# A change to a kernel

A Trainium2 kernel in Tile for eight cores. Each change is traced through the code before it is run; then its result is given, and at the end why.

## The inputs

From the reference program:

~~~python
kernel_name = 'mk_decoder_postln_d1_seqx_r4_506d6e'
~~~

The reference program's inputs, by name, type and shape, before any split over the cores:

~~~text
x: bfloat16 [32, 128, 256]
ctx_1024: bfloat16 [32, 128, 256]
L0_attn_W_xproj: bfloat16 [96, 256]
L0_attn_W_dt: bfloat16 [256, 64]
L0_attn_b_dt: bfloat16 [256]
L0_attn_A_log: bfloat16 [256, 16]
L0_xattn_Wq: bfloat16 [256, 256]
L0_xattn_Wk: bfloat16 [256, 256]
L0_xattn_Wv: bfloat16 [256, 256]
L0_xattn_Wo: bfloat16 [256, 256]
L0_xattn_ln_gamma: bfloat16 [256]
L0_xattn_ln_beta: bfloat16 [256]
L0_ffn_Wg: bfloat16 [256, 8]
L0_ffn_W1: bfloat16 [8, 256, 1024]
L0_ffn_b1: bfloat16 [8, 1024]
L0_ffn_W2: bfloat16 [8, 1024, 256]
L0_ffn_b2: bfloat16 [8, 256]
~~~

## The kernel

This version passes the check below.

~~~python
import contextlib
import itertools
import concourse.bass as bass
import concourse.tile as tile
from concourse import mybir
BF = mybir.dt.bfloat16
F32 = mybir.dt.float32
ALU = mybir.AluOpType
ACT = mybir.ActivationFunctionType
AX = mybir.AxisListType
ALL = ("core_a", "core_b", "hbm")
GROUPS = [list(range(8))]
P = 128
NB = 4
D = 256
NS = 16
NH = 16
NE = 8
FF = 1024
KTOP = 1024
EPS = 1e-5
def input_shard_spec():
    return {
        "x": (ALL, None, None),
        "ctx_1024": (ALL, None, None),
    }
def kernel(tc: tile.TileContext, ins: dict, outs: list) -> None:
    nc = tc.nc
    with contextlib.ExitStack() as st:
        build(tc, nc, ins, outs[0], st)
def build(tc, nc, ins, out, st):
    ET = mybir.EngineType
    pid = nc.sync.partition_id()
    pid_v = nc.vector.partition_id()
    cp = st.enter_context(tc.sbuf_pool(name="const", bufs=1))
    wp = st.enter_context(tc.sbuf_pool(name="work", bufs=2))
    sp = st.enter_context(tc.sbuf_pool(name="small", bufs=4))
    dp = st.enter_context(tc.tile_pool(name="dram", bufs=1, space=bass.MemoryType.DRAM))
    ps = st.enter_context(tc.psum_pool(name="ps", bufs=2))
    man = contextlib.ExitStack()
    man.enter_context(tc.manual_schedule(engines={ET.PE, ET.Activation, ET.DVE, ET.Pool, ET.SP}))
    def psum_dbx():
        return ps.tile([P, 512], F32, name="dbx", tag="dbx", bufs=3)
    def psum_y():
        return ps.tile([P, 256], F32, name="yacc", tag="yacc", bufs=1)
    def psum_big():
        return ps.tile([P, 512], F32, name="big", tag="big", bufs=3)
    def psum_sm(shape, dt=F32):
        return ps.tile(shape, dt, name="sm", tag="sm", bufs=1)
    ones = cp.tile([P, P], BF, name="ones")
    nc.vector.memset(ones[:], 1.0)
    ident = cp.tile([P, P], BF, name="ident")
    nc.gpsimd.affine_select(
        out=ident[:], in_=ones[:], compare_op=ALU.is_equal, fill=0.0, base=0, pattern=[[-1, P]], channel_multiplier=1
    )
    def transpose(dst, src, n):
        nc.tensor.transpose(dst, src, ident[0:n, 0:n])
    warm = ps.tile([P, P], F32, name="warm", tag="yacc", bufs=1)
    for _ in range(28):
        nc.tensor.matmul(warm[:], ones[:], ones[:], start=True, stop=True)
    x_g = [cp.tile([P, 2, D], BF, name=f"x_sb{g}") for g in range(2)]
    x_sb = [x_g[b // 2][:, b % 2] for b in range(NB)]
    xr = ins["x"][:].rearrange("b t d -> t b d")
    wx_n = cp.tile([96, D], BF, name="wx_n")
    nc.scalar.dma_start(out=wx_n[:], in_=ins["L0_attn_W_xproj"][:])
    nc.sync.dma_start(out=x_g[0][:], in_=xr[:, 0:2])
    wdt_n = cp.tile([P, 2, 64], BF, name="wdt_n")
    nc.scalar.dma_start(out=wdt_n[:], in_=ins["L0_attn_W_dt"][:].rearrange("(k p) r -> p k r", p=P))
    alog = cp.tile([P, 2, NS], BF, name="alog")
    nc.sync.dma_start(out=alog[:], in_=ins["L0_attn_A_log"][:].rearrange("(k p) n -> p k n", p=P))
    vec_n = cp.tile([6, P], BF, name="vec_n")
    nc.scalar.dma_start(out=vec_n[0:2, :], in_=ins["L0_attn_b_dt"][:].rearrange("(k p) -> k p", p=P))
    nc.scalar.dma_start(out=vec_n[2:4, :], in_=ins["L0_xattn_ln_gamma"][:].rearrange("(k p) -> k p", p=P))
    nc.scalar.dma_start(out=vec_n[4:6, :], in_=ins["L0_xattn_ln_beta"][:].rearrange("(k p) -> k p", p=P))
    nc.sync.dma_start(out=x_g[1][:], in_=xr[:, 2:4])
    c_sb = cp.tile([P, NB, D], BF, name="c_sb")
    nc.sync.dma_start(out=c_sb[:], in_=ins["ctx_1024"][:].rearrange("b t d -> t b d"))
    w_n = {}
    for nm in ("Wk", "Wv", "Wq", "Wo"):
        w_n[nm] = cp.tile([P, 2, D], BF, name="n_" + nm)
    def load_w(nm):
        nc.sync.dma_start(out=w_n[nm][:], in_=ins["L0_xattn_" + nm][:].rearrange("(k p) d -> p k d", p=P))
    negA = cp.tile([P, 2, NS], F32, name="negA")
    nc.scalar.activation(negA[:], alog[:], ACT.Exp)
    wxT = cp.tile([P, 2, 96], BF, name="wxT")
    t = psum_sm([P, 2, 96], BF)
    for k in range(2):
        transpose(t[:, k], wx_n[:, k * P : (k + 1) * P], 96)
    nc.vector.tensor_copy(wxT[:], t[:])
    xT = cp.tile([P, 2, NB, P], BF, name="xT")
    for g in range(2):
        t = psum_big()[:].bitcast(BF).rearrange("p (k b l) -> p k b l", k=4, b=2)[:, 0:2]
        for bb in range(2):
            for k in range(2):
                transpose(t[:, k, bb], x_sb[2 * g + bb][:, k * P : (k + 1) * P], P)
        nc.vector.tensor_copy(xT[:, :, 2 * g : 2 * g + 2], t)
    wdtT = cp.tile([64, 2, P], BF, name="wdtT")
    t = psum_sm([64, 2, P], BF)
    for k in range(2):
        transpose(t[:, k], wdt_n[:, k, :], P)
    nc.vector.tensor_copy(wdtT[:], t[:])
    vT_ps = psum_sm([P, 6], BF)
    transpose(vT_ps[:], vec_n[:], 6)
    vT = cp.tile([P, 6], F32, name="vT")
    nc.vector.tensor_copy(vT[:], vT_ps[:])
    xTf = xT[:].rearrange("p k b l -> p k (b l)")
    dtl = cp.tile([64, NB * P], BF, name="dtl")
    pl = psum_big()
    for k in range(2):
        nc.tensor.matmul(pl[0:64, :], wxT[:, k, 0:64], xTf[:, k, :], start=(k == 0), stop=(k == 1))
    nc.vector.tensor_copy(dtl[:], pl[0:64, :])
    pz = [psum_dbx(), psum_dbx()]
    delta_t = [cp.tile([P, NB, P], BF, name=f"delta{dt}") for dt in range(2)]
    delta = [[delta_t[dt][:, 2 * g : 2 * g + 2] for dt in range(2)] for g in range(2)]
    for dt in range(2):
        nc.tensor.matmul(pz[dt][:], wdtT[:, dt, :], dtl[:], start=True, stop=True)
        nc.scalar.activation(
            delta_t[dt][:].rearrange("p b l -> p (b l)"), pz[dt][:], ACT.Softplus, bias=vT[:, dt : dt + 1]
        )
    nc.scalar.preload_act_table_set("natural_log_exp_and_others")
    def act_e(*args, **kw):
        return nc.scalar.activation(*args, **kw).ins
    pb = psum_sm([P, NB, NS])
    for b in range(NB):
        for k in range(2):
            nc.tensor.matmul(pb[:, b, :], xT[:, k, b], wxT[:, k, 64:80], start=(k == 0), stop=(k == 1))
    b_tok = cp.tile([P, NB, NS], BF, name="b_tok")
    nc.vector.tensor_copy(b_tok[:], pb[:])
    pc = psum_big()
    for k in range(2):
        nc.tensor.matmul(pc[0:16, :], wxT[:, k, 80:96], xTf[:, k, :], start=(k == 0), stop=(k == 1))
    cT = cp.tile([16, NB, P], BF, name="cT")
    nc.vector.tensor_copy(cT[:].rearrange("n b l -> n (b l)"), pc[0:16, :])
    u = [cp.tile([P, D], BF, name=f"u{b}") for b in range(NB)]
    c_dram = dp.tile([NB, NS, P], BF, name="c_dram")
    bdiag = [[None] * 4 for _ in range(NB)]
    def make_u(b):
        t = psum_sm([P, D], BF)
        for dt in range(2):
            transpose(t[:, dt * P : (dt + 1) * P], delta[b // 2][dt][:, b % 2, :], P)
        nc.vector.tensor_tensor(u[b][:], t[:], x_sb[b], ALU.mult)
    def make_bdiag(b, c, eng):
        bd = wp.tile([P, 4, P], BF, name="bdiag", tag="bdiag", bufs=8)
        bsrc = b_tok[:, b, c * 4 : c * 4 + 4].unsqueeze(2).to_broadcast([P, 4, P])
        if eng is nc.gpsimd:
            nc.gpsimd.affine_select(
                out=bd[:], in_=bsrc, compare_op=ALU.is_equal, fill=0.0, base=0, pattern=[[0, 4], [-1, P]], channel_multiplier=1
            )
        else:
            eng.tensor_tensor(bd[:], ident[:].unsqueeze(1).to_broadcast([P, 4, P]), bsrc, ALU.mult)
        bdiag[b][c] = bd
    a_t = {}
    def make_a_tile(g, dt, c):
        a = cp.tile([P, 2, 4, P], BF, name="a", tag=f"a{dt}{c}")
        nc.gpsimd.memset(a[:, :, :, 0:1], 0.0)
        a_t[g, dt, c] = a
    def exp_a(g, dt, n):
        act_e(
            a_t[g, dt, n // 4][:, :, n % 4, 1:P],
            delta[g][dt][:, :, 1:P],
            ACT.Exp,
            scale=negA[:, dt, n : n + 1],
        )
    for dt in range(2):
        for c in range(4):
            make_a_tile(0, dt, c)
    nc.vector.tensor_scalar(negA[:], negA[:], -1.0, None, ALU.mult)
    make_u(0)
    make_bdiag(0, 0, nc.vector)
    for c in range(1, 4):
        make_bdiag(0, c, nc.gpsimd)
    for n in range(4):
        exp_a(0, 0, n)
    for b in range(1, NB):
        make_u(b)
    c_bc = []
    def load_cbc(b):
        cb = cp.tile([P, NS * P], BF, name="c_bc", tag="cbc", bufs=2)
        nc.sync.dma_start(
            out=cb[:], in_=c_dram[b].rearrange("n l -> (n l)").unsqueeze(0).to_broadcast([P, NS * P])
        )
        c_bc.append(cb)
    nc.sync.dma_start(out=c_dram[:].rearrange("b n l -> n b l"), in_=cT[:])
    load_w("Wk")
    load_cbc(0)
    load_w("Wv")
    load_w("Wq")
    load_cbc(1)
    load_w("Wo")
    wg = cp.tile([P, 2, NE], BF, name="wg")
    nc.sync.dma_start(out=wg[:], in_=ins["L0_ffn_Wg"][:].rearrange("(k p) e -> p k e", p=P))
    wgc = cp.tile([P, 2, 1], BF, name="wgc")
    nc.sync.dma_start(
        out=wgc[:], in_=ins["L0_ffn_Wg"][:].rearrange("(k p) e -> p k e", p=P)[:, :, bass.ds(pid, 1)]
    )
    b1_n = cp.tile([64, P], BF, name="b1_n")
    nc.sync.dma_start(out=b1_n[:], in_=ins["L0_ffn_b1"][:].rearrange("e (f p) -> (e f) p", p=P))
    b2_sb = cp.tile([NE, D], BF, name="b2_sb")
    nc.sync.dma_start(out=b2_sb[:], in_=ins["L0_ffn_b2"][:])
    w1 = []
    w2 = []
    for e in range(NE):
        t1 = cp.tile([P, 2, FF], BF, name=f"w1_{e}")
        nc.sync.dma_start(out=t1[:], in_=ins["L0_ffn_W1"][e].rearrange("(k p) f -> p k f", p=P))
        t2 = cp.tile([P, 8, D], BF, name=f"w2_{e}")
        nc.sync.dma_start(out=t2[:], in_=ins["L0_ffn_W2"][e].rearrange("(k p) d -> p k d", p=P))
        w1.append(t1)
        w2.append(t2)
        if e == 3:
            load_cbc(2)
    load_cbc(3)
    hm = cp.tile([P, 8], BF, name="hm")
    nc.gpsimd.affine_select(
        out=hm[:], in_=ones[:, 0:8], compare_op=ALU.is_ge, fill=0.0, base=0, pattern=[[-16, 8]], channel_multiplier=1
    )
    nc.gpsimd.affine_select(
        out=hm[:], in_=hm[:], compare_op=ALU.is_ge, fill=0.0, base=15, pattern=[[16, 8]], channel_multiplier=-1
    )
    qsc = cp.tile([P, 4], F32, name="qsc")
    nc.gpsimd.tensor_scalar(qsc[:], vT[:, 2:6], 0.25, None, ALU.mult)
    iota_p = cp.tile([P, 1], F32, name="iota_p")
    nc.gpsimd.iota(iota_p[:], pattern=[[0, 1]], base=0, channel_multiplier=1, allow_small_or_imprecise_dtypes=True)
    nhalf = cp.tile([P, 1], F32, name="nhalf")
    nc.gpsimd.memset(nhalf[:], -0.5)
    eps_t = cp.tile([P, 1], F32, name="eps_t")
    nc.gpsimd.memset(eps_t[:], EPS)
    last_exp = [None]
    def ln_stats(src, late=False):
        stt = sp.tile([P, 6], F32, name="bnst")
        nc.vector.bn_stats(stt[:], src)
        mv = sp.tile([P, 2], F32, name="bnmv")
        nc.vector.bn_aggr(mv[:], stt[:])
        rs = sp.tile([P, 2], F32, name="rstd")
        if late:
            nc.gpsimd.tensor_scalar(rs[:, 1:2], mv[:, 1:2], EPS, None, ALU.add)
            nc.gpsimd.tensor_tensor(rs[:, 0:1], rs[:, 1:2], nhalf[:], ALU.pow)
        else:
            act_e(rs[:, 1:2], mv[:, 1:2], ACT.Ln, bias=eps_t[:])
            last_exp[0] = act_e(rs[:, 0:1], rs[:, 1:2], ACT.Exp, scale=-0.5)
        return mv, rs
    def ln_nmr(mr):
        mv, rs = mr
        nm = sp.tile([P, 2], F32, name="nm")
        nc.scalar.activation(nm[:, 1:2], mv[:, 0:1], ACT.Copy, scale=-1.0)
        nc.scalar.activation(nm[:, 0:1], nm[:, 1:2], ACT.Copy, scale=rs[:, 0:1])
        return nm
    def ln_apply_act(dst, src, mr, nm):
        nc.scalar.activation(dst, src, ACT.Identity, scale=mr[1][:, 0:1], bias=nm[:, 0:1])
    def ln_apply(dst, src, mr):
        mv, rs = mr
        nc.vector.tensor_scalar(dst, src, mv[:, 0:1], rs[:, 0:1], ALU.subtract, ALU.mult)
    wT = {}
    def make_wT(nm):
        wT[nm] = cp.tile([P, 2, D], BF, name="T_" + nm)
        t = psum_big()[:].bitcast(BF).rearrange("p (k d) -> p k d", k=4)[:, 0:2]
        for ki in range(2):
            for ko in range(2):
                transpose(t[:, ki, ko * P : (ko + 1) * P], w_n[nm][:, ko, ki * P : (ki + 1) * P], P)
        nc.vector.tensor_copy(wT[nm][:], t)
    kmask = {}
    v_aug = {}
    def kv(b):
        t = psum_sm([P, 2, P], BF)
        for k in range(2):
            transpose(t[:, k], c_sb[:, b, k * P : (k + 1) * P], P)
        cTb = wp.tile([P, 2, P], BF, name="cTb")
        nc.scalar.copy(cTb[:], t[:])
        yield
        pk = psum_big()
        for k in range(2):
            nc.tensor.matmul(pk[:, 0:D], cTb[:, k], wT["Wk"][:, k], start=(k == 0), stop=(k == 1))
        for k in range(2):
            nc.tensor.matmul(pk[:, D : 2 * D], cTb[:, k], wT["Wv"][:, k], start=(k == 0), stop=(k == 1))
        yield
        mr = ln_stats(pk[:, 0:D])
        va = cp.tile([P, NH, 17], BF, name=f"vaug{b}")
        nc.gpsimd.memset(va[:, :, 16:17], 1.0)
        nc.vector.tensor_copy(va[:, :, 0:16], pk[:, D : 2 * D].rearrange("p (h d) -> p h d", h=NH))
        v_aug[b] = va
        yield
        kn = wp.tile([P, D], BF, name="kn")
        ln_apply(kn[:], pk[:, 0:D], mr)
        t = psum_sm([P, 2, P], BF)
        for k in range(2):
            transpose(t[:, k], kn[:, k * P : (k + 1) * P], P)
        kT = wp.tile([P, 2, P], BF, name="kT", bufs=2)
        if b < 2:
            yield
        for k in range(2):
            if b < 2:
                nc.vector.tensor_scalar(
                    kT[:, k], t[:, k], vT[:, 2 + k : 3 + k], vT[:, 4 + k : 5 + k], ALU.mult, ALU.add
                )
            else:
                nc.scalar.activation(
                    kT[:, k], t[:, k], ACT.Identity, scale=vT[:, 2 + k : 3 + k], bias=vT[:, 4 + k : 5 + k]
                )
        if b >= 2:
            yield
        km = cp.tile([P, 2, 8, P], BF, name="kmask", bufs=2)
        kmask[b] = km
        def mask_part(k, q):
            nc.gpsimd.tensor_tensor(
                km[:, k, q * 4 : q * 4 + 4],
                kT[:, k].unsqueeze(1).to_broadcast([P, 4, P]),
                hm[:, q * 4 : q * 4 + 4].unsqueeze(2).to_broadcast([P, 4, P]),
                ALU.mult,
            )
        mask_part(0, 0)
        mask_part(0, 1)
        yield
        mask_part(1, 0)
        mask_part(1, 1)
        yield
    negm = []
    for i in range(2):
        nm_t = cp.tile([P, P], BF, name=f"negm{i}")
        nc.gpsimd.memset(nm_t[:], 0.0)
        negm.append(nm_t)
    x2m12 = cp.tile([P, 2, D], BF, name="x2m12")
    x2m0 = cp.tile([P, D], BF, name="x2m0")
    x2m3 = cp.tile([P, D], BF, name="x2m3")
    x2m = [x2m0[:], x2m12[:, 0], x2m12[:, 1], x2m3[:]]
    xm = [cp.tile([P, 2, P], BF, name=f"xm{b}") for b in range(NB)]
    x2T = [cp.tile([P, 2, P], BF, name=f"x2T{b}") for b in range(NB)]
    pys = {}
    pd = {}
    def dbx(j):
        b, dt, ng = j // 8, (j % 8) // 4, j % 4
        pd[j] = psum_dbx()
        nc.tensor.matmul(
            pd[j][:],
            u[b][:, dt * P : (dt + 1) * P],
            bdiag[b][ng][:].rearrange("p n l -> p (n l)"),
            start=True,
            stop=True,
        )
    hcs = {}
    def ymm(b, q):
        dt, g2 = q // 2, q % 2
        if q == 0:
            pys[b] = psum_y()
            nc.tensor.matmul(pys[b][:], ident[:], x_sb[b], start=True, stop=True)
        for n in range(8):
            nc.tensor.matmul(
                pys[b][:, dt * P : (dt + 1) * P],
                hcs[b, q][:, n * P : (n + 1) * P],
                ident[:],
                start=False,
                stop=(g2 == 1 and n == 7),
                skip_group_check=True,
            )
    POOL_HC = {(b, q) for b in range(3) for q in (0, 1, 2)} | {(3, 0)}
    def stage1(b):
        for q in range(4):
            dt, g2 = q // 2, q % 2
            h = wp.tile([P, 8 * P], BF, name="h", bufs=2)
            for g in range(2):
                j = b * 8 + q * 2 + g
                nc.vector.tensor_tensor_scan(
                    h[:, g * 512 : (g + 1) * 512],
                    a_t[b // 2, dt, g2 * 2 + g][:, b % 2].rearrange("p n l -> p (n l)"),
                    pd[j][:],
                    0.0,
                    ALU.mult,
                    ALU.add,
                )
                if 0 < j < 30:
                    dbx(j + 2)
                if g == 0:
                    hc = wp.tile([P, 8 * P], BF, name="hc", bufs=3)
                    hcs[b, q] = hc
                    if q >= 2:
                        ymm(b, q - 2)
                sl = slice(g * 512, (g + 1) * 512)
                if (b, q) in POOL_HC:
                    nc.gpsimd.tensor_tensor(
                        hc[:, sl], h[:, sl], c_bc[b][:, g2 * 1024 + g * 512 : g2 * 1024 + (g + 1) * 512], ALU.mult
                    )
                elif g == 1:
                    nc.vector.tensor_tensor(hc[:], h[:], c_bc[b][:, g2 * 1024 : (g2 + 1) * 1024], ALU.mult)
                yield
        ymm(b, 2)
        ymm(b, 3)
        yield
    def attention(b):
        x1 = wp.tile([P, D], BF, name="x1")
        mr = ln_stats(pys[b][:], late=(b == 3))
        nm = ln_nmr(mr) if 3 > b >= 1 else None
        yield
        if 3 > b >= 1:
            ln_apply_act(x1[:], pys[b][:], mr, nm)
        else:
            ln_apply(x1[:], pys[b][:], mr)
        t = psum_sm([P, 2, P], BF)
        for k in range(2):
            transpose(t[:, k], x1[:, k * P : (k + 1) * P], P)
        x1T = wp.tile([P, 2, P], BF, name="x1T")
        nc.scalar.copy(x1T[:], t[:])
        pq = psum_big()[:, 0:D]
        for k in range(2):
            nc.tensor.matmul(pq, x1T[:, k], wT["Wq"][:, k], start=(k == 0), stop=(k == 1))
        yield
        mr = ln_stats(pq, late=(b == 3))
        nm = ln_nmr(mr) if 3 > b >= 1 else None
        yield
        qn = wp.tile([P, D], BF, name="qn")
        if 3 > b >= 1:
            ln_apply_act(qn[:], pq, mr, nm)
        else:
            ln_apply(qn[:], pq, mr)
        t = psum_sm([P, 2, P], BF)
        for k in range(2):
            transpose(t[:, k], qn[:, k * P : (k + 1) * P], P)
        qT = wp.tile([P, 2, P], BF, name="qT")
        for k in range(2):
            nc.scalar.activation(
                qT[:, k], t[:, k], ACT.Identity, scale=qsc[:, k : k + 1], bias=qsc[:, 2 + k : 3 + k]
            )
        mx = sp.tile([P, NH], F32, name="mx")
        def smax(c):
            s_ps = psum_big()
            nc.tensor.matmul(
                s_ps[:],
                qT[:, c // 2],
                kmask[b][:, c // 2, (c % 2) * 4 : (c % 2) * 4 + 4, :].rearrange("p h k -> p (h k)"),
                start=True,
                stop=True,
            )
            return s_ps
        def smax2(c, s_ps):
            nc.vector.tensor_reduce(
                mx[:, c * 4 : (c + 1) * 4], s_ps[:].rearrange("p (h k) -> p h k", h=4), AX.X, ALU.max
            )
        s0 = smax(0)
        s1 = smax(1)
        yield
        smax2(0, s0)
        s2 = smax(2)
        smax2(1, s1)
        s3 = smax(3)
        yield
        smax2(2, s2)
        smax2(3, s3)
        ngm = negm[b % 2]
        nc.vector.tensor_scalar(ngm[:, 0:NH], mx[:], -1.0, None, ALU.mult)
        t = psum_sm([P, P], BF)
        transpose(t[:], ngm[:], P)
        mT = wp.tile([P, P], BF, name="mT")
        nc.scalar.copy(mT[:], t[:])
        ats_ = {}
        def st_exp(c):
            st_ps = psum_big()
            for hh in range(4):
                h = c * 4 + hh
                o = st_ps[:, hh * P : (hh + 1) * P]
                nc.tensor.matmul(o, kmask[b][:, c // 2, h % 8, :], qT[:, c // 2], start=True, stop=False)
                nc.tensor.matmul(o, ident[:, h : h + 1].to_broadcast([P, P]), mT[:], start=False, stop=True)
            at = wp.tile([P, 512], BF, name="at", bufs=2)
            act_e(at[:], st_ps[:], ACT.Exp)
            ats_[c] = at
        yield
        st_exp(0)
        st_exp(1)
        yield
        pctx = psum_big()[:, 0 : NH * 17].rearrange("p (h d) -> p h d", h=NH)
        def ctx(c):
            for hh in range(4):
                h = c * 4 + hh
                nc.tensor.matmul(
                    pctx[:, h, :], ats_[c][:, hh * P : (hh + 1) * P], v_aug[b][:, h, :], start=True, stop=True
                )
        ctx(0)
        st_exp(2)
        ctx(1)
        st_exp(3)
        yield
        ctx(2)
        ctx(3)
        yield
        rc = sp.tile([P, NH, 1], F32, name="rc")
        nc.vector.reciprocal(rc[:], pctx[:, :, 16:17])
        cn = wp.tile([P, NH, 16], BF, name="cn")
        nc.vector.tensor_tensor(cn[:], pctx[:, :, 0:16], rc[:].to_broadcast([P, NH, 16]), ALU.mult)
        t = psum_sm([P, 2, P], BF)
        cnf = cn[:].rearrange("p h d -> p (h d)")
        for k in range(2):
            transpose(t[:, k], cnf[:, k * P : (k + 1) * P], P)
        cnT = wp.tile([P, 2, P], BF, name="cnT")
        nc.scalar.copy(cnT[:], t[:])
        po = psum_big()[:, 0:D]
        nc.tensor.matmul(po, ident[:], x1[:], start=True, stop=False)
        for k in range(2):
            nc.tensor.matmul(po, cnT[:, k], wT["Wo"][:, k], start=False, stop=(k == 1))
        yield
        mr = ln_stats(po, late=(b == 3))
        nm = ln_nmr(mr) if 3 > b >= 1 else None
        yield
        x2 = wp.tile([P, D], BF, name="x2")
        if 3 > b >= 1:
            ln_apply_act(x2[:], po, mr, nm)
        else:
            ln_apply(x2[:], po, mr)
        t = psum_sm([P, 2, P], BF)
        for k in range(2):
            transpose(t[:, k], x2[:, k * P : (k + 1) * P], P)
        nc.scalar.copy(x2T[b][:], t[:])
        gather_x2(b)
        yield
    wgr = cp.tile([P, 2, P], BF, name="wgr")
    rng = cp.tile([P, 1], F32, name="rng")
    def route_setup():
        for k in range(2):
            nc.vector.tensor_copy(wgr[:, k], wgc[:, k].to_broadcast([P, P]))
        pn = psum_sm([P, 1])
        for k in range(2):
            nc.tensor.matmul(pn[:], wgr[:, k], wgc[:, k], start=(k == 0), stop=(k == 1))
        phalf = cp.tile([P, 1], F32, name="phalf")
        nc.gpsimd.memset(phalf[:], 0.5)
        nc.vector.tensor_scalar(rng[:], pn[:], 1e-20, None, ALU.add)
        nc.gpsimd.tensor_tensor(rng[:], rng[:], phalf[:], ALU.pow)
    b1T = cp.tile([P, 64], F32, name="b1T")
    def make_b1T():
        t = psum_sm([P, 64], BF)
        transpose(t[:], b1_n[:], 64)
        nc.vector.tensor_copy(b1T[:], t[:])
    R2 = 32.0 * 1.02
    s_all = [cp.tile([P, 2, 512], F32, name=f"s_all{b}") for b in range(NB)]
    s_loc = [cp.tile([P, NE], F32, name=f"s_loc{b}") for b in range(NB)]
    ev = {}
    def gather_x2(b):
        ev[b] = wp.tile([P, 8, 2 * P], BF, name="ev", tag="ev", bufs=2)
        with tc.collective(replica_groups=GROUPS, shared_outs=[ev[b][:]], sems=1) as cc:
            inc = cc.remote_dma_broadcast_einops(
                ev[b][:],
                x2T[b][:].rearrange("p k t -> p (k t)"),
                remote_sem=cc.sems[0],
                repeat="R p f -> S p R f",
            )
            cc.wait_inc(cc.sems[0], inc, acquire=[ev[b][:]], expected_ns=3500)
    def logits(b, engs):
        for half in range(2):
            pr = psum_big()
            for k in range(2):
                nc.tensor.matmul(
                    pr[:].rearrange("p (r t) -> p r t", r=4),
                    wgr[:, k],
                    ev[b][:, half * 4 : (half + 1) * 4, k * P : (k + 1) * P],
                    start=(k == 0),
                    stop=(k == 1),
                )
            if engs[half] is nc.scalar:
                nc.scalar.copy(s_all[b][:, half], pr[:])
            else:
                nc.vector.tensor_copy(s_all[b][:, half], pr[:])
    def mix(b):
        for k in range(2):
            nc.vector.tensor_copy(
                xm[b][:, k].rearrange("p (r t) -> p r t", r=8), ev[b][:, :, bass.ds(pid_v * 16 + k * P, 16)]
            )
        yield
        t = psum_sm([P, 2, P], BF)
        for k in range(2):
            transpose(t[:, k], xm[b][:, k], P)
        nc.scalar.copy(x2m[b], t[:].rearrange("p k t -> p (k t)"))
        pl = psum_sm([P, NE])
        for k in range(2):
            nc.tensor.matmul(pl[:], xm[b][:, k], wg[:, k], start=(k == 0), stop=(k == 1))
        yield
        nc.vector.tensor_copy(s_loc[b][:], pl[:])
        yield
    o_sb = {}
    def make_o(b):
        o = cp.tile([P, NE, D], BF, name=f"o{b}")
        o_sb[b] = [o[:, e] for e in range(NE)]
    def psum_ffn():
        return psum_dbx()
    def ffn_single(b):
        make_o(b)
        prev = None
        pend = []
        def flush():
            while pend:
                dst, po = pend.pop()
                nc.vector.tensor_copy(dst, po[:, 0:D])
        def l1(e, hf, hid):
            ph = psum_ffn()
            for f4 in range(4):
                f = hf * 4 + f4
                for k in range(2):
                    nc.tensor.matmul(
                        ph[:, f4 * P : (f4 + 1) * P],
                        w1[e][:, k, f * P : (f + 1) * P],
                        xm[b][:, k],
                        start=(k == 0),
                        stop=(k == 1),
                    )
            for f4 in range(4):
                f = hf * 4 + f4
                nc.scalar.activation(
                    hid[:, f], ph[:, f4 * P : (f4 + 1) * P], ACT.Gelu, bias=b1T[:, e * 8 + f : e * 8 + f + 1]
                )
        def l2(e, hid):
            po = psum_ffn()
            for f in range(8):
                nc.tensor.matmul(po[:, 0:D], hid[:, f], w2[e][:, f], start=(f == 0), stop=(f == 7))
            pend.append((o_sb[b][e], po))
        for e in range(NE):
            hid = wp.tile([P, 8, P], BF, name="hid", bufs=2)
            l1(e, 0, hid)
            flush()
            yield
            l1(e, 1, hid)
            if prev is not None:
                l2(*prev)
            prev = (e, hid)
            yield
        flush()
        l2(*prev)
        yield
        flush()
        yield
    thr = cp.tile([P, NE, 1], F32, name="thr")
    tstate = {}
    junk = cp.tile([P, 1024], mybir.dt.uint8, name="junk")
    def thr_begin(r):
        if r == 0:
            lo = cp.tile([P, 1], F32, name="lo0")
            nc.vector.tensor_scalar(lo[:], rng[:], -R2 / 2, None, ALU.mult)
            tstate["lo"] = lo
        step = cp.tile([P, 1], F32, name=f"step{r}")
        nc.vector.tensor_scalar(step[:], rng[:], R2 / (128.0 ** (r + 1)), None, ALU.mult)
        tp = cp.tile([P, 1], F32, name=f"tp{r}")
        nc.vector.scalar_tensor_tensor(tp[:], iota_p[:], step[:, 0:1], tstate["lo"][:], ALU.mult, ALU.add)
        tstate["step"], tstate["tp"] = step, tp
        tstate["cnt"] = cp.tile([P, NB], F32, name=f"cnt{r}")
    def thr_count(b, act=False):
        src = s_all[b][:].rearrange("p h t -> p (h t)")
        dst = tstate["cnt"][:, b : b + 1]
        if act:
            ntp = cp.tile([P, 1], F32, name="ntp", bufs=2)
            nc.vector.tensor_scalar(ntp[:], tstate["tp"][:], -1.0, None, ALU.mult)
            junk2 = cp.tile([P, 1024], BF, name="junk2")
            sg = cp.tile([P, 1], F32, name="sg", bufs=2)
            nc.scalar.activation(junk2[:], src, ACT.Sign, bias=ntp[:], accum_out=sg[:])
            nc.vector.tensor_scalar(dst, sg[:], 0.5, 512.0, ALU.mult, ALU.add)
        else:
            nc.vector.tensor_scalar(junk[:], src, tstate["tp"][:, 0:1], 0.0, ALU.is_ge, ALU.add, accum_out=dst)
    def thr_end(r):
        cs = cp.tile([P, 1], F32, name=f"cs{r}")
        nc.vector.tensor_reduce(cs[:], tstate["cnt"][:], AX.X, ALU.add)
        ind = cp.tile([P, 1], BF, name=f"ind{r}")
        nc.vector.tensor_scalar(ind[:], cs[:], float(KTOP) - 0.5, None, ALU.is_ge)
        pj = psum_sm([P, 1])
        nc.tensor.matmul(pj[:], ones[:], ind[:], start=True, stop=True)
        jm = cp.tile([P, 1], F32, name=f"jm{r}")
        nc.vector.tensor_scalar(jm[:], pj[:], -1.0, 0.0, ALU.add, ALU.max)
        lo2 = cp.tile([P, 1], F32, name=f"lo{r + 1}")
        nc.vector.scalar_tensor_tensor(lo2[:], jm[:], tstate["step"][:, 0:1], tstate["lo"][:], ALU.mult, ALU.add)
        tstate["lo"] = lo2
    gm = cp.tile([P, NB, NE], F32, name="gm")
    gmb = cp.tile([P, NB, NE], BF, name="gmb")
    gt = cp.tile([P, NB, NE], F32, name="gt")
    msk = cp.tile([P, NB, NE], F32, name="msk")
    def thresholds():
        for r in range(1, 3):
            thr_begin(r)
            for b in range(4):
                thr_count(b, act=b >= 2)
            thr_end(r)
        with tc.collective(replica_groups=GROUPS, shared_outs=[thr[:]], sems=1) as cc:
            inc = cc.remote_dma_broadcast_einops(
                thr[:], tstate["lo"][:], remote_sem=cc.sems[0], repeat="R p f -> S p R f"
            )
            cc.wait_inc(cc.sems[0], inc, acquire=[thr[:]], expected_ns=600)
    def gate_vals(b):
        nc.scalar.activation(gt[:, b], s_loc[b][:], ACT.Tanh, scale=0.5)
        nc.vector.tensor_scalar(gt[:, b], gt[:, b], 0.5, 0.5, ALU.mult, ALU.add)
    def gates():
        for b in (1, 2, 3, 0):
            nc.vector.tensor_tensor(msk[:, b], s_loc[b][:], thr[:].rearrange("p e o -> p (e o)"), ALU.is_ge)
        nc.vector.tensor_tensor(gm[:], gt[:], msk[:], ALU.mult)
        nc.vector.tensor_copy(gmb[:], gm[:])
    NSP = 3
    upper = cp.tile([P, P], BF, name="upper")
    nc.gpsimd.affine_select(
        out=upper[:], in_=ones[:], compare_op=ALU.is_ge, fill=0.0, base=0, pattern=[[1, P]], channel_multiplier=-1
    )
    iota_s = cp.tile([P, P], BF, name="iota_s")
    nc.gpsimd.iota(
        iota_s[:], pattern=[[1, P]], base=1, channel_multiplier=0, allow_small_or_imprecise_dtypes=True
    )
    posm = cp.tile([P, NSP, NE], F32, name="posm")
    cnt_i = cp.tile([1, 1], mybir.dt.int32, name="cnt_i")
    def ranks():
        mskb = cp.tile([P, NB, NE], BF, name="mskb")
        nc.vector.tensor_copy(mskb[:], msk[:])
        pr = psum_sm([P, 4, NE])
        nc.tensor.matmul(pr[:, 0:3], upper[:], mskb[:, 1:4], start=True, stop=True)
        nc.tensor.matmul(
            pr[:, 1:3], ones[:], mskb[:, 1:2].to_broadcast([P, 2, NE]), start=False, stop=True, skip_group_check=True
        )
        nc.tensor.matmul(pr[:, 2:3], ones[:], mskb[:, 2:3], start=False, stop=True, skip_group_check=True)
        nc.vector.tensor_tensor(posm[:], pr[:, 0:3], msk[:, 1:4], ALU.mult)
        pc = psum_sm([P, NE])
        for b in range(1, 4):
            nc.tensor.matmul(pc[:], ones[:], mskb[:, b], start=(b == 1), stop=(b == 3))
        cm = cp.tile([P, 1], F32, name="cm")
        nc.vector.tensor_reduce(cm[:], pc[:], AX.X, ALU.max)
        nc.vector.tensor_copy(cnt_i[:], cm[0:1, :])
    accs = []
    def acc_start():
        a12 = psum_dbx()
        a3 = psum_y()
        accs.extend([a12[:, 0:D], a12[:, D : 2 * D], a3[:]])
        nc.tensor.matmul(a12[:], ident[:], x2m12[:].rearrange("p b d -> p (b d)"), start=True, stop=True)
        nc.tensor.matmul(a3[:], ident[:], x2m3[:], start=True, stop=True)
        for i in range(NSP):
            b = i + 1
            t = psum_sm([NE, P], BF)
            transpose(t[:], gmb[:, b], P)
            gmT = wp.tile([NE, P], BF, name="gmT")
            nc.vector.tensor_copy(gmT[:], t[:])
            nc.tensor.matmul(accs[i], gmT[:], b2_sb[:], start=False, stop=True, skip_group_check=True)
    def sparse_pass(r):
        if r == 0:
            pos = posm
        else:
            pos = cp.tile([P, NSP, NE], F32, name=f"posm{r}")
            nc.vector.tensor_scalar(pos[:], posm[:], -128.0 * r, None, ALU.add)
        for e in range(NE):
            pt = wp.tile([P, NSP, P], BF, name="pt", bufs=2)
            for i in range(NSP):
                nc.vector.tensor_scalar(pt[:, i], iota_s[:], pos[:, i, e : e + 1], None, ALU.is_equal)
            pg = psum_dbx()
            for k in range(2):
                for i in range(NSP):
                    nc.tensor.matmul(
                        pg[:, k * P : (k + 1) * P],
                        x2m[i + 1][:, k * P : (k + 1) * P],
                        pt[:, i],
                        start=(i == 0),
                        stop=(i == NSP - 1),
                    )
            for i in range(NSP):
                nc.tensor.matmul(
                    pg[:, 256:257], pt[:, i], gmb[:, i + 1, e : e + 1], start=(i == 0), stop=(i == NSP - 1)
                )
            xe = wp.tile([P, 2, P], BF, name="xe")
            nc.scalar.copy(xe[:].rearrange("p k t -> p (k t)"), pg[:, 0:256])
            gs = sp.tile([P, 1], F32, name="gs")
            nc.vector.tensor_copy(gs[:], pg[:, 256:257])
            tp = psum_sm([P, NSP, P], BF)
            for i in range(NSP):
                transpose(tp[:, i], pt[:, i], P)
            ptT = wp.tile([P, NSP, P], BF, name="ptT")
            nc.vector.tensor_copy(ptT[:], tp[:])
            hid = wp.tile([P, 8, P], BF, name="hid", bufs=2)
            for hf in range(2):
                ph = psum_big()
                for f4 in range(4):
                    f = hf * 4 + f4
                    for k in range(2):
                        nc.tensor.matmul(
                            ph[:, f4 * P : (f4 + 1) * P],
                            w1[e][:, k, f * P : (f + 1) * P],
                            xe[:, k],
                            start=(k == 0),
                            stop=(k == 1),
                        )
                for f4 in range(4):
                    f = hf * 4 + f4
                    nc.scalar.activation(
                        hid[:, f], ph[:, f4 * P : (f4 + 1) * P], ACT.Gelu, bias=b1T[:, e * 8 + f : e * 8 + f + 1]
                    )
            po = psum_big()
            for f in range(8):
                nc.tensor.matmul(po[:, 0:D], hid[:, f], w2[e][:, f], start=(f == 0), stop=(f == 7))
            oe = wp.tile([P, D], BF, name="oe")
            nc.vector.tensor_scalar(oe[:], po[:, 0:D], gs[:], None, ALU.mult)
            for i in range(NSP):
                nc.tensor.matmul(
                    accs[i],
                    ptT[:, i],
                    oe[:],
                    start=False,
                    stop=True,
                    skip_group_check=True,
                )
    def combine(b):
        t = psum_sm([NE, P], BF)
        transpose(t[:], gmb[:, b], P)
        gmT = wp.tile([NE, P], BF, name="gmT")
        nc.vector.tensor_copy(gmT[:], t[:])
        pr = psum_big()[:, 0:D]
        nc.tensor.matmul(pr, ident[:], x2m[b], start=True, stop=False)
        nc.tensor.matmul(pr, gmT[:], b2_sb[:], start=False, stop=False)
        for e in range(NE):
            dg = wp.tile([P, P], BF, name="dg", bufs=3)
            nc.vector.tensor_scalar(dg[:], ident[:], gm[:, b, e : e + 1], None, ALU.mult)
            nc.tensor.matmul(pr, dg[:], o_sb[b][e], start=False, stop=(e == NE - 1))
        finish(b, pr)
    outr = out[:].rearrange("(R b) (r t) d -> b R t r d", b=NB, t=16)
    def finish(b, src):
        mr = ln_stats(src, late=True)
        x3 = wp.tile([P, D], BF, name="x3")
        ln_apply(x3[:], src, mr)
        fin = wp.tile([P, 8, D], BF, name="fin", tag="ev", bufs=2)
        with tc.collective(replica_groups=GROUPS, shared_outs=[fin[:]], sems=1) as cc:
            inc = cc.remote_dma_broadcast_einops(fin[:], x3[:], remote_sem=cc.sems[0], repeat="R p f -> S p R f")
            cc.wait_inc(cc.sems[0], inc, acquire=[fin[:]], expected_ns=3500)
        for R in range(8):
            nc.sync.dma_start(out=outr[b, R], in_=fin[R * 16 : (R + 1) * 16])
    def adv(g, n=1):
        for _ in range(n):
            if next(g, "end") == "end":
                return False
        return True
    def acts(lst):
        for f in lst:
            f()
            yield
    def exp_iter(g):
        for dt in range(2):
            for n in range(NS):
                if g == 0 and dt == 0 and n < 4:
                    continue
                if g == 1 and n % 4 == 0:
                    make_a_tile(1, dt, n // 4)
                exp_a(g, dt, n)
                yield
    ex0 = exp_iter(0)
    ex1 = exp_iter(1)
    kvg = [kv(b) for b in range(NB)]
    mx = [mix(b) for b in range(NB)]
    atg = [attention(b) for b in range(NB)]
    def bd(b, c):
        return lambda: make_bdiag(b, c, nc.gpsimd)
    def kvs(b):
        return lambda: adv(kvg[b])
    def wt(nm):
        return lambda: make_wT(nm)
    def mk_u(b):
        return lambda: make_u(b)
    side = {
        0: {
            0: [wt("Wk"), kvs(0), bd(1, 0)],
            1: [wt("Wv"), kvs(0)],
            2: [kvs(0), kvs(1)],
            3: [kvs(0), kvs(1), bd(1, 1)],
            4: [kvs(0), kvs(1)],
            5: [kvs(0), kvs(1), bd(1, 2)],
            6: [kvs(1), wt("Wq")],
            7: [kvs(1), bd(1, 3), wt("Wo")],
        },
        1: {
            0: [],
            1: [bd(2, 0)],
            2: [bd(2, 1)],
            4: [bd(2, 2)],
            6: [bd(2, 3)],
            7: [kvs(2)],
        },
        2: {
            0: [kvs(2), bd(3, 0)],
            1: [kvs(2), bd(3, 1)],
            2: [kvs(2)],
            3: [kvs(2), bd(3, 2)],
            4: [kvs(2), bd(3, 3)],
            7: [kvs(3)],
        },
        3: {
            0: [kvs(3)],
            1: [kvs(3)],
            2: [kvs(3)],
            3: [kvs(3)],
            4: [kvs(3)],
        },
    }
    adv(ex0, 4)
    for j in range(3):
        dbx(j)
    for b in range(NB):
        s = stage1(b)
        for i in range(8):
            adv(s)
            if b == 3 and i == 7:
                adv(s)
            if b >= 2 and i < 4:
                adv(atg[b - 2])
            for f in side[b].get(i, ()):
                f()
            if b >= 1:
                adv(atg[b - 1])
            if b == 3 and i >= 4:
                adv(atg[2])
            if b == 3 and i == 3:
                route_setup()
            if b == 3 and i == 4:
                make_b1T()
            if b == 3 and i == 5:
                logits(0, (nc.scalar, nc.scalar))
                thr_begin(0)
            if b == 3 and i >= 5:
                adv(mx[0])
            if b == 0:
                adv(ex0, 4)
            elif b == 1 and i > 0:
                adv(ex1, 3)
            elif b == 2:
                adv(ex1, 3)
        if b < 3:
            adv(s)
    ffn0 = ffn_single(0)
    for i in range(12):
        adv(atg[3])
        if i in (2, 3, 4):
            adv(mx[1])
        if i == 1:
            logits(1, (nc.scalar, nc.vector))
        if i == 5:
            thr_count(0)
            thr_count(1)
        if i == 8:
            logits(2, (nc.scalar, nc.vector))
        if i in (9, 10, 11):
            adv(mx[2])
        if i not in (5, 6, 7):
            adv(ffn0, 2)
    thr_count(2)
    while adv(ffn0):
        pass
    man.close()
    st.enter_context(tc.manual_schedule(engines={ET.SP}))
    logits(3, (nc.scalar, nc.vector))
    thr_count(3)
    thr_end(0)
    for _ in mx[3]:
        pass
    for b in range(NB):
        gate_vals(b)
    thresholds()
    gates()
    ranks()
    acc_start()
    sparse_pass(0)
    combine(0)
    cnt_v = nc.values_load(cnt_i[:], min_val=0, max_val=NSP * P)
    with tc.If(cnt_v > P):
        sparse_pass(1)
        sparse_pass(2)
    for i in range(NSP):
        finish(i + 1, accs[i])
~~~

## The check

Each version is built for the chip and then run in the instruction-level simulator with its race detector on. The run must end, and the outputs must be finite and agree with the reference within bounds. A version can fail by a data race, a semaphore race, a deadlock, NaN or inf, wrong values, a read of memory that it has not written, or a refusal by the build. The simulator fills memory that was never written with NaN and refuses most reads of bytes that still belong to an earlier tile. Tile gives a tile its slot at its first write; tiles of one tag take their slots in the order in which the code first writes them, while other ready work may be reordered; a deadlock over slots is found when the kernel is built.

## Change 1, to the kernel above

~~~diff
--- before.py
+++ after.py
@@ -643,9 +643,14 @@
             junk2 = cp.tile([P, 1024], BF, name="junk2")
             sg = cp.tile([P, 1], F32, name="sg", bufs=2)
             nc.scalar.activation(junk2[:], src, ACT.Sign, bias=ntp[:], accum_out=sg[:])
-            nc.vector.tensor_scalar(dst, sg[:], 0.5, 512.0, ALU.mult, ALU.add)
+            late_cnt.append((dst, sg))
         else:
             nc.vector.tensor_scalar(junk[:], src, tstate["tp"][:, 0:1], 0.0, ALU.is_ge, ALU.add, accum_out=dst)
+    late_cnt = []
+    def thr_finish():
+        while late_cnt:
+            dst, sg = late_cnt.pop(0)
+            nc.vector.tensor_scalar(dst, sg[:], 0.5, 512.0, ALU.mult, ALU.add)
     def thr_end(r):
         cs = cp.tile([P, 1], F32, name=f"cs{r}")
         nc.vector.tensor_reduce(cs[:], tstate["cnt"][:], AX.X, ALU.add)
@@ -663,11 +668,6 @@
     gt = cp.tile([P, NB, NE], F32, name="gt")
     msk = cp.tile([P, NB, NE], F32, name="msk")
     def thresholds():
-        for r in range(1, 3):
-            thr_begin(r)
-            for b in range(4):
-                thr_count(b, act=b >= 2)
-            thr_end(r)
         with tc.collective(replica_groups=GROUPS, shared_outs=[thr[:]], sems=1) as cc:
             inc = cc.remote_dma_broadcast_einops(
                 thr[:], tstate["lo"][:], remote_sem=cc.sems[0], repeat="R p f -> S p R f"
@@ -923,23 +923,37 @@
             thr_count(1)
         if i == 8:
             logits(2, (nc.scalar, nc.vector))
-        if i in (9, 10, 11):
+        if i in (10, 11):
             adv(mx[2])
         if i not in (5, 6, 7):
-            adv(ffn0, 2)
+            adv(ffn0)
+    adv(mx[2], 3)
+    for b in range(3):
+        gate_vals(b)
     thr_count(2)
+    adv(ffn0, 3)
+    logits(3, (nc.scalar, nc.vector))
+    thr_count(3)
+    adv(mx[3])
+    thr_end(0)
+    adv(mx[3])
+    for r in (1, 2):
+        thr_begin(r)
+        for b in (2, 3):
+            thr_count(b, act=True)
+        for b in (0, 1):
+            thr_count(b)
+        adv(ffn0, 2)
+        thr_finish()
+        thr_end(r)
+        if r == 1:
+            adv(mx[3], 2)
+            gate_vals(3)
+    thresholds()
     while adv(ffn0):
         pass
     man.close()
     st.enter_context(tc.manual_schedule(engines={ET.SP}))
-    logits(3, (nc.scalar, nc.vector))
-    thr_count(3)
-    thr_end(0)
-    for _ in mx[3]:
-        pass
-    for b in range(NB):
-        gate_vals(b)
-    thresholds()
     gates()
     ranks()
     acc_start()
~~~

### Trace

1. The diff, hunk by hunk.
 - `thr_count(act=True)`: the DVE op that turns `sg` into `dst` is replaced by `late_cnt.append((dst, sg))`. New list `late_cnt`, new `thr_finish()`. Tags `sg` and `ntp` (bufs=2), `junk2` (one slot), columns 2 and 3 of `cnt{r}`.
 - `thresholds()`: the two refinement rounds leave it; only the broadcast of `tstate["lo"]` into `thr` stays.
 - The 12-trip loop: `mx[2]` advances at i = 10, 11 instead of 9, 10, 11; `ffn0` advances by one instead of two.
 - After the loop: the tail of `mx[2]`, `gate_vals(0..2)`, `logits(3)`, `mx[3]`, `thr_end(0)`, both rounds and `thresholds()` now stand before `man.close()`, interleaved with `ffn0`. PSUM tags `sm` (bufs=1), `big` (3), `dbx` (3).
 - After `man.close()`: the old copies of those calls are removed.

2. Deferred `sg`. Could a third `sg` claim a slot before the first is read? Each round makes two (b = 2, 3), and `thr_finish()` reads both before `thr_end(r)`. Round 2 makes its pair after that, so two slots suffice. `thr_end` reads `tstate["cnt"]` with `dst` columns 2 and 3 written by `thr_finish` and columns 0 and 1 by the DVE `accum_out`. All four columns are written before `tensor_reduce`. `late_cnt` is bound in `build` before the first call with `act=True`, so the closure resolves. The moved op is an SBUF `[P, 1]` `tensor_scalar`, the same instruction as earlier. Closed.

3. `ffn0` trips. `ffn_single` yields 16 times in the e loop, then twice more. The loop gives 9 advances (i outside 5, 6, 7): the ninth is `l1(4, 0)` plus a flush. Three more give `l1(4,1)` with `l2(3)`, then `l1(5,0)` with a flush, then `l1(5,1)` with `l2(4)`. At that point one `po` of tag `dbx` is pending. Does something else need `dbx` before the next flush? `logits` uses `big`; `thr_end` and `mix` use `sm`; `acc_start` comes after the `while`. Per advance at most one `ph` and one pending `po` live together, against three slots. The two advances in r = 1 run `l1(6,0)`, flush, `l1(6,1)`, `l2(5)`; those in r = 2 do e = 7. `while adv(ffn0)` finishes the last `l2` and flush. No trouble.

4. `mx[2]` and `attention(3)`. `attention` has 12 yields, so i = 11 is the step with the x2 transposes and `gather_x2(3)`. `mix` has three steps: the copy to `xm`; then transposes, `x2m` copy and the `pl = psum_sm([P, NE])` matmuls; then `tensor_copy(s_loc, pl)`. Now step 1 falls at i = 10, step 2 at i = 11 after `attention`'s last `psum_sm`, and step 3 at once in `adv(mx[2], 3)`. In between only `ffn0` runs, on `dbx`. The single `sm` slot is freed before its next use. The extra advances meet the end and return False.

5. `gate_vals(0..2)` reads `s_loc[0]`, `s_loc[1]`, `s_loc[2]`. Their writers are `mx[0]` (three advances at b = 3, i = 5, 6, 7), `mx[1]` (i = 2, 3, 4) and the step above. `gate_vals(3)` follows `adv(mx[3], 2)`. Every read has an earlier writer.

6. `ev` slots (bufs=2). `ev[3]` takes the slot of `ev[1]`, whose readers are `logits(1)` at i = 1 and `mx[1]` step 1 at i = 2, both ahead of the gather at i = 11. `logits(3)` and `mx[3]` step 1 read `ev[3]` after it. Its release precedes the `fin` tiles. Fine.

7. The `sm` tag around `mx[3]`, by hand. `psum_sm` gives `tag="sm", bufs=1`, so one slot serves every shape.
 - `adv(mx[3])`, first: only the DVE copies to `xm[3]`.
 - `thr_end(0)`: `pj` takes `sm`; the DVE op `jm` reads it, and the slot is free again.
 - `adv(mx[3])`, second: `t` takes `sm`, ACT copies it to `x2m[3]`; then `pl` takes `sm`, written by two matmuls, and the generator yields. The only reader of `pl` is `nc.vector.tensor_copy(s_loc[b][:], pl[:])`, in the third step.
 - r = 1: `thr_begin(1)`, `thr_count(2, 3)` with ACT, `thr_count(0, 1)` on DVE, two `ffn0` advances, `thr_finish()`. None uses `sm` and none reads `pl`.
 - `thr_end(1)`: `pj = psum_sm([P, 1])`, then `matmul(pj, ones, ind)`, then `nc.vector.tensor_scalar(jm[:], pj[:], ...)`.
 - Only afterwards, under `if r == 1`, `adv(mx[3], 2)` performs the third step, the copy from `pl`.

8. Can the copy of `pl` run ahead of `jm`? The block lies before `man.close()`, and `man` holds `manual_schedule` over PE, Activation, DVE, Pool and SP, so the DVE keeps the written order: `cs`, `ind`, `jm`, `lo2`, then the `s_loc[3]` copy. The Trainium skill (TensorE page) calls the VectorE queue strict FIFO, so nothing overtakes at run time either. The chain: the `pj` matmul needs the `sm` slot; the slot needs the release of `pl`; that release needs the DVE copy to `s_loc[3]`; that copy stands behind `jm`; `jm` needs the `pj` matmul. The cycle is closed and independent of timing.

9. Is the earlier version's `mx[2]` the same shape and hence evidence against this? There `pl` was open at i = 10 and `attention(3)` took `sm` at i = 11 before the `s_loc` copy. But that tile's reader was `nc.scalar.copy(x2T...)` on ACT, and the DVE's `ln_apply` before the `s_loc` copy did not depend on the new `sm` tile. The DVE could reach its copy and free the slot. Here the reader of the new tile is on the DVE itself, ahead of the copy. The old `mx[3]` ran to its end in one `for` loop with no `sm` user between.

10. Remaining places. `thresholds()` broadcasts `tstate["lo"]` from `thr_end(2)`, and `gates()` reads `thr` after it. In r = 2 `pj` would find `sm` free. `logits(3)` needs two `big` slots, and `attention(3)` has already read its last `po`. Nothing further.

11. Weighing. The one fault is the cycle over the single `sm` slot between `pl` of `mix(3)` and `pj` of `thr_end(1)`. It holds on every schedule that keeps the DVE in written order, and is found over slots when the kernel is built, before any value can be compared. The forecast is a deadlock.

Verdict before the run: it deadlocks (chance of passing: 4 in 100).

### Result

The version deadlocked.

~~~text
concourse.bass_interp.DeadlockException: Deadlock detected!
Tile sm_1897 (needed by I-1898, InstMatmult from kernel.py::660) is waiting for a slot of tag 'sm' (without tag= or offset=, a tile's tag is its name) of pool 'ps' (bufs=1); all of that tag's slots are held by sm_1834.
If the tiles on a line above must be live at the same time, raise bufs= for their tag or give some of them another tag.
Core 0, ins I-1900, InstTensorScalarPtr from kernel.py::662 deadlocked waiting for instruction I-1898, InstMatmult from kernel.py::660 to complete in instruction I-1900
Core 0, ins I-1902, InstTensorScalarPtr from kernel.py::664 deadlocked waiting for instruction I-1900, InstTensorScalarPtr from kernel.py::662 to complete in instruction I-1902
Core 0, ins I-1903, InstTensorCopy from kernel.py::570 deadlocked waiting for instruction I-1902, InstTensorScalarPtr from kernel.py::664 to start in instruction I-1903
Core 0, ins I-1904, InstActivation from kernel.py::677 deadlocked waiting for instruction I-1903, InstTensorCopy from kernel.py::570 to complete in instruction I-1904
Core 0, ins I-1905, InstTensorScalarPtr from kernel.py::678 deadlocked waiting for instruction I-1904, InstActivation from kernel.py::677 to complete in instruction I-1905
Core 0, ins I-1905, InstTensorScalarPtr from kernel.py::678 deadlocked waiting for instruction I-1903, InstTensorCopy from kernel.py::570 to start in instruction I-1905
Core 0, ins I-1907, InstTensorScalarPtr from kernel.py::632 deadlocked waiting for instruction I-1905, InstTensorScalarPtr from kernel.py::678 to start in instruction I-1907
Core 0, ins I-1909, InstTensorScalarPtr from kernel.py::634 deadlocked waiting for instruction I-1907, InstTensorScalarPtr from kernel.py::632 to complete in instruction I-1909
Core 0, ins I-1909, InstTensorScalarPtr from kernel.py::634 deadlocked waiting for instruction I-1902, InstTensorScalarPtr from kernel.py::664 to complete in instruction I-1909
Core 0, ins I-1912, InstTensorScalarPtr from /opt
~~~

## Trying a fix

Steps 7 and 8 found it: sm_1834 is likely `pl` of `mix(3)`, sm_1897 is `pj` (I-1898), and the `s_loc` copy I-1903 stands behind I-1900 and I-1902. The message is cut later. The repair must write that copy before `thr_end(1)`, keeping the round's overlap.

~~~diff
--- before.py
+++ after.py
@@ -946,7 +946,8 @@
         adv(ffn0, 2)
         thr_finish()
+        if r == 1:
+            adv(mx[3], 2)
         thr_end(r)
         if r == 1:
-            adv(mx[3], 2)
             gate_vals(3)
     thresholds()
~~~

The `s_loc[3]` copy now precedes `jm` on DVE and waits only for the `pl` matmuls, which PE has before `pj`, so the `sm` slot comes free. No tile or slot is added, and `gate_vals(3)` still follows its input. The remaining risk is a second fault hidden by the deadlock, in the interleaved `ffn0` or the earlier threshold broadcast; the `dbx`, `hid` and `sg` orders show none. Chance of passing: 88 in 100.

The patched version passed the check.

The run confirms that issuing the `s_loc[3]` copy before `thr_end(1)` cures the deadlock for the check; it was not run on a chip. Only the copy's place behind `cs`, `ind`, `jm` and `lo2` is given up. "The repair must" is too strong: another tag for `pl` or `pj`, as the message allows, could also part them, untested; with the present `bufs` and without `offset=` it would have to be one of the existing tags, since `sm`, `yacc`, `big` and `dbx` already take all eight PSUM banks. "Waits only for the `pl` matmuls" omits `thr_finish()`, which precedes the copy in the DVE's order.

## Why change 1 failed

Rule, from the code and the message: under a manual schedule that orders the engine, a tile's last reader must not stand behind a same-engine instruction that needs a later tile of its one-slot tag.

Before the change `for _ in mx[3]: pass` ran the generator to its end, with no `sm` user between `pl` and its copy.

On a chip. The build stops while the instructions are being ordered, so no program exists and nothing reaches a chip.

The trace in hindsight. Step 7 decided it, by following the one `sm` slot from `pl` across the first refinement round to `pj`. Step 8 closed the cycle through the DVE's written order, and the message repeats that chain.

The recounts hold: `attention` has 12 yields, `ffn_single` has 16 plus 2, the loop gives 9 `ffn0` advances, and `l2(4)` is pending after three more.

The other doubts (`sg` slots, `dbx`, `ev`, `s_loc`) stay in the patched version, which moves only the last advance of `mx[3]`; its pass leaves no fault of theirs for the checker.

To carry over. When generator steps are spread among other work under a manual schedule, check every tile of a one-slot tag left open across a yield: its last reader must be issued before any same-engine instruction that depends on the next tile of that tag.
